# A change to a kernel

A Trainium2 kernel in raw Bass. Each change is traced through the code before it is run; then its result is given, and at the end why.

## The inputs

From the reference program:

~~~python
kernel_name = 'mk_adaln_d1_jaxref_r4_29dfa2'
~~~

The reference program's inputs, by name, type and shape:

~~~text
L0_attn_x: float32 [2, 2048, 256]
L0_attn_Wq: float32 [256, 1024]
L0_attn_bq: float32 [1024]
L0_attn_Wk: float32 [256, 1024]
L0_attn_bk: float32 [1024]
L0_attn_Wv: float32 [256, 1024]
L0_attn_bv: float32 [1024]
L0_attn_Wo: float32 [1024, 256]
L0_attn_bo: float32 [256]
L0_ffn_wqkv: float32 [2, 256, 1536]
L0_ffn_q_scale: float32 [2, 64]
L0_ffn_k_scale: float32 [2, 64]
L0_ffn_wo: float32 [2, 512, 256]
L0_ffn_ln_g: float32 [2, 256]
L0_ffn_ln_b: float32 [2, 256]
L0_ffn_w1: float32 [2, 256, 1364]
L0_ffn_b1: float32 [2, 1364]
L0_ffn_w2: float32 [2, 682, 256]
L0_ffn_b2: float32 [2, 256]
L0_c: float32 [2, 256]
L0_wmod: float32 [256, 1536]
~~~

## The kernel

This version passes the check below. Parts that the changes do not touch are left out, as marked.

~~~python
from contextlib import ExitStack
import numpy as np
import concourse.bass as bass
from concourse import mybir
F32 = mybir.dt.float32
F32R = mybir.dt.float32r
BF16 = mybir.dt.bfloat16
ALU = mybir.AluOpType
ACT = mybir.ActivationFunctionType
AX_X = mybir.AxisListType.X
P = 128
B, N, D = 2, 2048, 256
HALVES = D // P
T = 512
CHUNKS = N // T
EPS = 1e-5
HEADS, DH = 16, 64
PAIRS = HEADS // 2
KT = N // P
CP = CHUNKS // 2
STEPS = CP * KT
PRING = 4
# ... lines 23 to 28 left out
QK_ITEMS, V_ITEMS = CHUNKS, 4
# ... lines 30 to 32 left out
RING_MAX = KT * CHUNKS
TURN_PLACES = (2, 1)
RING_PAIR = 2 * (RING_MAX + CP) + sum(TURN_PLACES) + V_ITEMS + WO_ITEMS
ALL_PAIRS = B * PAIRS
COUPLES = RING_MAX // 2
# ... lines 38 to 41 left out
LAYERS, LHEADS, WIN = 2, 8, 128
INNER = LHEADS * DH
LPAIRS = LHEADS // 2
WINDOWS = N // WIN
# ... lines 46 to 48 left out
SLOTS = 4
# ... lines 50 to 60 left out
def shape_constants():
    f = np.float32
    eye = np.eye(P, dtype=f)
    half = np.arange(0, DH, 2, dtype=f)
# ... lines 65 to 82 left out
def adaln_block(nc, x, Wq, bq, Wk, bk, Wv, bv, Wo, bo, wqkv, q_scale, k_scale, wo, ln_g, ln_b, w1, b1, w2, b2,
            c_in, wmod, eye, rot, masks, out):
    ctx = ExitStack()
    with ctx, nc.allow_non_contiguous_dma(reason="small per-feature vectors, a feature a partition"):
        def sb(name, shape, dt=F32, at=ctx):
            return at.enter_context(nc.sbuf_tensor(name, shape, dt))
        def sem(name):
            return ctx.enter_context(nc.semaphore(name))
# ... lines 91 to 110 left out
        h_next = sb("h_next", [P, KT, D], at=turned)
        turned.close()
        wqkv_h = [sb(f"w{n}_h", [P, HALVES, T], F32R) for n in "qkv"]
        qk_sq = sb("qk_sq", [P, 2 * INNER])
        early = ExitStack()
        x_last = sb("x_last", [P, 4, D], at=early)
        early.close()
# ... lines 118 to 138 stand in the diff
        x_tail = sb("x_tail", [P, 12, D], at=att)
        st_sum = sb("st_sum", [P, KT], at=att)
        st_neg = sb("st_neg", [P, B, KT], at=att)
        st_ssq = sb("st_ssq", [P, B, KT], at=att)
        st_var = sb("st_var", [P, B, KT], at=att)
        st_rs = sb("st_rs", [P, B, KT], at=att)
        squares = [sb("squares", [P, 2, D], at=att), o_raw[0][:].rearrange("p (t d) -> p t d", d=D)]
# ... lines 146 to 202 left out
        psum = ctx.enter_context(nc.psum_tensor("psum", [P, 8, T], F32))
        QK_B, V_B, OL_B, NORM_AT = 4, 6, 7, 2
        S_BANK, O_BANK, M_BANK = 0, 4, 5
        id_in, c_raw, wm_in, bo_in = sem("id_in"), sem("c_raw"), sem("wm_in"), sem("bo_in")
        x0_in, x1_in = [sem(f"x0_in{q}") for q in range(QUADS)], sem("x1_in")
        sum_ok, neg_ok, sq_ok, var_ok, rs_ok, h0_ok = (sem(n) for n in ("sum_ok", "neg_ok", "sq_ok", "var_ok", "rs_ok", "h0_ok"))
        neg1_ok, sq1_ok, var1_ok, rs1_ok, h1_ok = (sem(n) for n in ("neg1_ok", "sq1_ok", "var1_ok", "rs1_ok", "h1_ok"))
        ht_full, ht_dve, ht_act = sem("ht_full"), sem("ht_dve"), sem("ht_act")
        vv_full, vv_ok, bo_full, gabo_ok, xt_full, xt_ok = (sem(n) for n in ("vv_full", "vv_ok", "bo_full", "gabo_ok", "xt_full", "xt_ok"))
        pm_full, pm_free, pm_turn, pm_neg = sem("pm_full"), sem("pm_free"), sem("pm_turn"), sem("pm_neg")
        cst = sem("cst")
        su_a, su_p, su_d = sem("su_a"), sem("su_p"), sem("su_d")
        bar = sem("bar")
        bar_left = sem("bar_left")
        ln_mu, ln_c, ln_sq, ln_var, ln_sd, ln_done = (sem("ln_" + s) for s in ("mu", "c", "sq", "var", "sd", "done"))
        ln_r = sem("ln_r")
        x_summed, sq_summed = sem("x_summed"), sem("sq_summed")
# ... lines 220 to 225 stand in the diff
        o_free, oT_ready = sem("o_free"), sem("oT_ready")
        mx_red, mrow = sem("mx_red"), sem("mrow")
        rcp_ok = sem("rcp_ok")
        ot_full, ot_tok = sem("ot_full"), sem("ot_tok")
        stored = [sem(f"stored{i}") for i in range(4)]
        mask_f_view = lp[:, 0:MASKS, :]
        tok_out = [lpT[:, i].rearrange("p s n -> p (s n)") for i in range(4)]
        lw_in, l1_in, msk_in, msk_ok = sem("lw_in"), sem("l1_in"), sem("msk_in"), sem("msk_ok")
        rot_ok, zp_ok = sem("rot_ok"), sem("zp_ok")
        hc_ok, qk_full, vl_full, sq_done, ss_done, rn_done = (sem(n) for n in ("hc_ok", "qk_full", "vl_full", "sq_done", "ss_done", "rn_done"))
        ru_done, rot_done, qkT_full, qkT_read, vl_read, pc_done = (sem(n) for n in ("ru_done", "rot_done", "qkT_full", "qkT_read", "vl_read", "pc_done"))
        ls_full, lneg_done, lexp_done, lrcp_done, lp_done = (sem(n) for n in ("ls_full", "lneg_done", "lexp_done", "lrcp_done", "lp_done"))
        lpT_full, lpT_read, ol_full, ol_read, lo_full, lo_read = (sem(n) for n in ("lpT_full", "lpT_read", "ol_full", "ol_read", "lo_full", "lo_read"))
        ag_full, gelu_done, ug_done, y_read = (sem(n) for n in ("ag_full", "gelu_done", "ug_done", "y_read"))
        hc_hi, wa_hi, wa_lo = sem("hc_hi"), sem("wa_hi"), sem("wa_lo")
        w_hi, w_lo, hn_hi, ug_hi, ug_lo, down_done = (sem(n) for n in ("w_hi", "w_lo", "hn_hi", "ug_hi", "ug_lo", "down_done"))
        fin_ok = sem("fin_ok")
# ... lines 243 to 245 left out
        GROUPS = STEPS // 2
        SUM0_GROUP = (KT + 5) // 2
        def max_places(outs):
            weight = [4] * (GROUPS - 1) + [0]
            weight[0] = 1
# ... lines 251 to 257 stand in the diff
            last = which == LAST
            maxima, projects = not (last and hh), not last
            outs = () if which == FIRST or hh else range(1, 1 + WO_ITEMS // 2)
            turns = range(TURN_GROUP, TURN_GROUP + TWINS) if which == BRIDGE and hh == 0 else ()
            placed = max_places([*outs, *turns])
            order = [("scores", 0), ("scores", 1)]
# ... lines 264 to 279 stand in the diff
                    if projects:
                        order += [("proj_qk", i) for i in range(QK_ITEMS)]
                order += [("values", 2 * g), ("values", 2 * g + 1)]
                if g == SUM0_GROUP:
                    order.append(("sum", 0))
            if projects and hh == 1:
                order += [("proj_v", i) for i in range(V_ITEMS)]
            order.append(("sum", 1))
            if last and hh:
                order += [("out", j) for j in range(WO_ITEMS)]
            return order
        def places(kind, j, hh):
            if kind == "turn":
# ... lines 293 to 299 stand in the diff
                rows = []
                for kind, j in head_order(which, hh):
                    rows.append((kind, j, r))
                    r += places(kind, j, hh)
                plans.append(rows)
            assert RING_PAIR % RING == 0 and BRIDGE_PLACES % RING == 0
            assert which == LAST or r == RING_PAIR + (BRIDGE_PLACES if which == BRIDGE else 0)
            return plans
        PLAN = [pair_plan(which) for which in (FIRST, MIDDLE, BRIDGE, LAST)]
# ... lines 309 to 314 stand in the diff
            return p * RING_PAIR + (BRIDGE_PLACES if behind else 0)
        ASIDE = {}
        for n, item in enumerate([("qk", i) for i in range(QK_ITEMS)] + [("v", i) for i in range(V_ITEMS)]
                                 + [("bo", i) for i in range(4)] + [("x", k) for k in range(2 * TWINS)]):
            ASIDE.setdefault(1 + n, []).append(item)
# ... lines 320 to 324 left out
        def phase_end(eng, phase):
            eng.drain().then_inc(bar, 1)
            eng.wait_ge(bar, 5 * (phase + 1))
            eng.sem_inc(bar_left, 1)
# ... lines 329 to 334 left out
        def sum_mean(pe, n, done):
            pe.wait_ge(ln_c, n + 1)
            pe.wait_ge(x_summed, done)
            pe.matmul(psum[:, 0, :], ones_ln[:], x_sum[:], start=True, stop=True).then_inc(ln_mu, 1)
        def sum_variance(pe, n, par, done):
            pe.wait_ge(sq_summed, done)
# ... lines 341 to 432 left out
        def weight_part(k, w1, w2):
# ... lines 434 to 436 left out
            lo, hi, size = W2_PARTS[k - len(W1_PARTS)]
# ... lines 438 to 442 left out
        def _(sp):
# ... lines 444 to 446 left out
            sp.dma_start(wmod_sb, wmod.rearrange("(h p) n -> p h n", p=P)).then_inc(wm_in, 16)
            for q in range(QUADS):
# ... lines 449 to 458 stand in the diff
            def load_wv(hp):
# ... lines 460 to 467 stand in the diff
            def free_head(p, hh):
                sp.wait_ge(pj_dup, head_index(p, hh) * QK_ITEMS + QK_ITEMS)
# ... lines 470 to 475 stand in the diff
                    else:
                        sp.wait_ge(ring_full, OFF_RING + rb + VALUES_READ)
# ... lines 478 to 481 left out
                if which != FIRST:
                    sp.wait_ge(ring_full, OFF_RING + rb + place(which, 0, "out") + 1)
# ... lines 484 to 489 stand in the diff
            load_wv(0)
            sp.dma_start(bo_t[:], bo.rearrange("(m p) -> p m", p=P)).then_inc(bo_in, 16)
            sp.dma_start(bv_t[:], bv.rearrange("(m p) -> p m", p=P)).then_inc(bo_in, 16)
# ... lines 493 to 499 stand in the diff
            with sp.Fori(1, PAIRS - 1) as hp:
                pair(hp, False, hp, hp + 1, MIDDLE)
            pair(PAIRS - 1, False, PAIRS - 1, 0, BRIDGE)
            pair(PAIRS, True, 0, 1, MIDDLE)
# ... lines 504 to 510 stand in the diff
            def load_attention(l):
                at_l = slice(l, l + 1) if isinstance(l, int) else bass.ds(l, 1)
# ... lines 513 to 516 left out
                for j, v in ((0, q_scale), (2, k_scale)):
                    row = v[at_l, :]
                    sp.dma_start(scales[:, j, :], row.broadcast_to([P, DH])).then_inc(lw_in, 16)
                    for o in range(2):
                        sp.dma_start(scales[:, j + 1, o * 32:(o + 1) * 32], row[:, (1 - o) * 32:(2 - o) * 32].broadcast_to([P, 32])).then_inc(lw_in, 16)
            def load_mlp(l):
                at_l = slice(l, l + 1)
                for h in range(HALVES):
                    src = w1[at_l, h * P:(h + 1) * P, :].rearrange("o p (j n) -> (o p) j n", j=2)
                    plain = HID - TWIN
                    for lo, hi, at in ((0, plain, 0), (plain, HID, 2 * plain)):
                        sp.dma_start(w1_l[:, h, at:at + 2 * (hi - lo)].rearrange("p (j n) -> p j n", j=2), src[:, :, lo:hi]).then_inc(l1_in, 16)
# ... lines 529 to 533 left out
                for dst, src in ((vec_g, ln_g), (vec_b, ln_b), (vec_b2, b2)):
                    sp.dma_start(dst[:], src[at_l, :].rearrange("o (h p) -> p (o h)", p=P)).then_inc(l1_in, 16)
                for j in range(2):
                    sp.dma_start(vec_b1[:, j, 0:FULL_TILES], b1[at_l, j * HID:j * HID + full].rearrange("o (k p) -> p (o k)", p=P)).then_inc(l1_in, 16)
                    for t in range(FULL_TILES, HT):
                        o, size = HID_TILES[t]
                        lo = gate_row(t) * j
                        sp.dma_start(vec_b1[lo:lo + size, j, t:t + 1], b1[at_l, j * HID + o:j * HID + o + size].rearrange("o p -> p o")).then_inc(l1_in, 16)
# ... lines 542 to 549 left out
            for t in range(B * KT):
                sp.wait_ge(ot_tok, t + 1)
                sp.dma_start(out[t // KT, t % KT * P:(t % KT + 1) * P, :], tok_out[t % 4]).then_inc(stored[t % 4], 16)
            for i in range(4):
                sp.wait_ge(stored[i], B * (4 * KT))
            sp.sem_inc(bar_left, 1)
            phase_end(sp, PH_STORE)
        @block.gpsimd
        def _(pool):
            pool.memset(ones_ln[:], 1.0 / D)
            pool.memset(ones[:], 1.0)
            pool.memset(epst[:], EPS)
# ... lines 562 to 569 stand in the diff
                at = slice(4 * q, 4 * q + 4)
                pool.tensor_tensor(st_rs[:, b, at], st_var[:, b, at], minus_half[:, 0:1].broadcast_to([P, 4]), ALU.pow).then_inc((rs_ok, rs1_ok)[b], 1)
            for q in range(QUADS):
                pool.wait_ge(var_ok, q + 1)
                inverse_deviation(0, q)
            for q in range(QUADS):
                at = slice(4 * q, 4 * q + 4)
                pool.wait_ge(sq1_ok, 4 * (q + 1))
                pool.tensor_scalar(st_var[:, 1, at], st_ssq[:, 1, at], 1.0 / D, EPS, ALU.mult, ALU.add).then_inc(var1_ok, 1)
# ... lines 579 to 585 left out
            def head_sums(G):
                for cp in range(CP):
                    for i, kt in enumerate(POOL_SEQ):
                        n = G * (CP * POOL_OPS) + OFF_POOL + cp * POOL_OPS + i
                        pool.wait_ge(pool_sum, n)
                        if kt == JOIN:
                            pool.wait_ge(dve_sum, G * (CP * DVE_OPS) + OFF_DVE + (cp + 1) * DVE_OPS)
                            pool.tensor_tensor(acc_p[cp][:], acc_p[cp][:], acc_d[cp][:], ALU.add).then_inc(pool_sum, 1)
                            continue
                        pool.wait_ge(exp_done, G * STEPS + cp * KT + kt + 1)
# ... lines 596 to 602 left out
            for l in range(LAYERS):
# ... lines 604 to 622 left out
                def pool_window(b, i, r):
                    n, left, part = n0 + b * WINDOWS + i * SLOTS + r, windows_left(b, i, r), split_part(b, i, r)
# ... lines 625 to 638 left out
                def shifted_sum(c):
                    pool.wait_ge(ln_mu, MLP_N[l] + c)
                    lo, hi = (xf[:, h, columns(c // CHUNKS, c % CHUNKS * T, T, shifted=h)] for h in range(HALVES))
# ... lines 642 to 657 left out
        def _(act):
            act.wait_ge(c_raw, 16 * HALVES)
            act.activation(csil[:], csil[:], ACT.Silu).then_inc(su_a, 1)
            for s, n in ((ln_sd, 1), (qkT_read, 1), (vl_read, 1), (lpT_read, ITEMS)):
                act.sem_inc(s, n)
            def centred_squares(b, q):
                for t in range(4):
# ... lines 665 to 667 left out
                    act.activation(squares[b][:, i % 2, :], x_quads[b][q][:, t, :], ACT.Square, bias=st_neg[:, b, i:i + 1], accum_out=st_ssq[:, b, i:i + 1]).then_inc((sq_ok, sq1_ok)[b], 1)
            def next_means(q):
                if q == 0:
                    act.wait_ge(x1_in, 16 * QUADS)
                for t in range(4):
# ... lines 673 to 675 left out
                    act.activation(copies[:, i % 2, :], x_quads[1][q][:, t, :], ACT.Copy, scale=-1.0 / D, accum_out=st_neg[:, 1, i:i + 1]).then_inc(neg1_ok, 1)
            def next_squares(q):
                act.wait_ge(neg1_ok, 4 * (q + 1))
# ... lines 679 to 691 stand in the diff
                for h in range(HALVES):
                    op = act.activation(xT[:, b, h, i * D:(i + 1) * D], psum[:, 1 + k % 3, h * D:(h + 1) * D], ACT.Identity, bias=gabo[:, b, h:h + 1])
# ... lines 694 to 698 left out
            for q in range(QUADS):
                act.wait_ge(ht_full, HALVES * q + 2)
                act.activation(hT[:, 1, q * T:(q + 1) * T], psum[:, HALVES * (q % 2) + 1, :], ACT.Identity, bias=mod[:, 1, 0:1], scale=mod[:, 3, 0:1]).then_inc(ht_act, 1)
            project(0, 0, 4)
            project(1, 1)
            for i in range(V_ITEMS):
                act.wait_ge(vv_full, i + 1)
                act.activation(vv[:, i * V_TILES:(i + 1) * V_TILES, :], psum[:, i, :].rearrange("p (t d) -> p t d", d=P), ACT.Copy).then_inc(vv_ok, 1)
# ... lines 707 to 709 left out
            act.wait_ge(gabo_ok, B)
# ... lines 711 to 714 left out
            def read_out(G, cp):
                act.wait_ge(pv_done, G * STEPS + OFF_S + (cp + 1) * KT)
                act.wait_ge(oT_ready, G * CP + cp + 1)
                act.activation(o_raw[cp][:], psum[:, O_BANK, :], ACT.Copy).then_inc(o_free, 1)
            def exps(G):
                for t in range(STEPS):
                    act.wait_ge(s_full, G * STEPS + t + 1)
                    act.wait_ge(pv_done, G * STEPS + OFF_S + t - PRING + 1)
                    cp, kt = divmod(t - PRING, KT)
# ... lines 724 to 743 left out
            for l in range(LAYERS):
# ... lines 745 to 761 left out
                def exp_item(n, it):
                    act.wait_ge(lneg_done, n * ITEMS + it + 1)
                    for h in range(IH):
                        hh = it * IH + h
                        op = act.activation(lp[:, hh, :], psum[:, 2 * it + h // 2, (h % 2) * 2 * WIN:(h % 2 + 1) * 2 * WIN], ACT.Exp,
                                            bias=lneg[:, hh:hh + 1], scale=1.0, accum_out=lsum[:, hh:hh + 1])
# ... lines 768 to 794 left out
                def act_window(b, i, r):
                    n, left, part = n0 + b * WINDOWS + i * SLOTS + r, windows_left(b, i, r), split_part(b, i, r)
# ... lines 797 to 841 left out
        def _(dve):
# ... lines 843 to 872 left out
            dve.tensor_copy(mod[:], psum[:, 0, 0:12 * B].rearrange("p (j b) -> p j b", b=B)).then_inc(su_d, 1)
            dve.wait_ge(su_d, 1)
            for j0 in (2, 8):
                dve.tensor_scalar(mod[:, j0:j0 + 2, :], mod[:, j0:j0 + 2, :], 1.0, None, ALU.add).then_inc(su_d, 1)
            dve.wait_ge(su_d, 3)
            for q in range(QUADS):
                dve.wait_ge(ht_full, HALVES * q + 1)
                dve.tensor_scalar(hT[:, 0, q * T:(q + 1) * T], psum[:, HALVES * (q % 2), :], mod[:, 2, 0:1], mod[:, 0, 0:1], ALU.mult, ALU.add).then_inc(ht_dve, 1)
# ... lines 881 to 884 left out
            dve.tensor_scalar(gsize[:], gsize[:], 0.25, None, ALU.max).then_inc(su_d, 1)
            dve.wait_ge(su_d, 6)
# ... lines 887 to 898 stand in the diff
                dve.wait_ge(su_d, 8)
                for b in range(B):
                    dve.tensor_tensor(gabo[:, b, :], mod[:, 4:6, b:b + 1].rearrange("p k o -> p (k o)"), bo_all[:], ALU.mult).then_inc(gabo_ok, 1)
            for i in range(QK_ITEMS):
# ... lines 903 to 919 stand in the diff
                return psum[:, M_BANK + i % RING, :]
# ... lines 921 to 935 stand in the diff
                for h in range(HALVES):
                    op = dve.tensor_scalar(hT[:, h, i * D:(i + 1) * D], ps[:, h * D:(h + 1) * D], mod[:, 2 + h, 1:2], mod[:, h, 1:2], ALU.mult, ALU.add)
                op.then_inc(ring_free, count)
            def add_sum(G, cp, j):
                kt = SUM_DVE[j]
                dve.wait_ge(exp_done, G * STEPS + cp * KT + kt + 1)
                if j:
                    dve.wait_ge(dve_sum, G * (CP * DVE_OPS) + OFF_DVE + cp * DVE_OPS + j)
                    dve.tensor_tensor(acc_d[cp][:], acc_d[cp][:], prob[kt % PRING][:], ALU.add).then_inc(dve_sum, 1)
                else:
                    dve.tensor_copy(acc_d[cp][:], prob[kt % PRING][:]).then_inc(dve_sum, 1)
            def normalise(G, rb, i, hh, cp):
                ps = ring_wait(rb, i)
                dve.reciprocal(ps, ps).then_inc(rcp_ok, 1)
                dve.wait_ge(rcp_ok, G * CP + cp + 1)
                dve.wait_ge(o_free, G * CP + cp + 2)
# ... lines 952 to 955 left out
                op.then_inc(ring_free, 1)
                dve.wait_ge(ring_free, OFF_RING + RING + rb + i + 1)
                dve.sem_inc(oT_ready, 1)
            def out_tile(b, rb, i, j):
                ps = ring_wait(rb, i)
                c, m = divmod(j, HALVES)
                xs = xT[:, b, m, c * T:(c + 1) * T]
                dve.scalar_tensor_tensor(xs, ps, mod[:, 4 + m, b:b + 1], xs, ALU.mult, ALU.add).then_inc(ring_free, 1)
            def pair(p, behind, b, which):
                rb = ring_base(p, behind)
                for hh in range(2):
# ... lines 967 to 975 stand in the diff
                            next_hidden(rb, r, j, places(kind, j, hh))
                        elif kind == "values":
                            cp, kt = divmod(j, KT)
                            if kt in SUM_DVE:
                                add_sum(G, cp, SUM_DVE.index(kt))
                        elif kind == "sum":
# ... lines 982 to 1006 left out
            for l in range(LAYERS):
# ... lines 1008 to 1014 left out
                def rotate_start(n, w):
# ... lines 1016 to 1024 left out
                    for a in range(2):
                        dve.tensor_tensor(u[:, a], qk[:, a], tab[:, a, 0:1, :].broadcast_to([P, LHEADS, DH]), ALU.mult)
                        for o in range(2):
                            dst, src = slice(o * 32, (o + 1) * 32), slice((1 - o) * 32, (2 - o) * 32)
# ... lines 1029 to 1067 left out
                def residual(n, at):
                    b, w = at
                    dve.wait_ge(lo_full, n + 1)
                    cols = columns(b, w * WIN, WIN)
                    dve.tensor_tensor(xf[:, :, cols], xf[:, :, cols], psum[:, OL_B, 0:HALVES * WIN].rearrange("p (h n) -> p h n", n=WIN), ALU.add).then_inc(lo_read, 1)
                def dve_window(b, i, r):
                    n, left = n0 + b * WINDOWS + i * SLOTS + r, windows_left(b, i, r)
# ... lines 1075 to 1148 left out
        def _(pe):
# ... lines 1150 to 1156 left out
            pe.sem_inc(ring_full, OFF_RING + WO_ITEMS)
            pe.sem_inc(pv_done, OFF_S)
            pe.sem_inc(ln_var, 2)
            pe.sem_inc(down_done, 3)
# ... lines 1161 to 1180 left out
                pe.wait_ge(ht_dve, q + 1)
            def ring_slot(rb, r):
                pe.wait_ge(ring_free, OFF_RING + rb + r + 1)
# ... lines 1184 to 1192 stand in the diff
                for t in range(V_TILES):
                    tt = i * V_TILES + t
                    for h in range(HALVES):
                        mm = pe.matmul(ps[:, t * P:(t + 1) * P], hT[:, h, tt * P:(tt + 1) * P], wv_p[:, h, :],
                                       start=(h == 0), stop=(h == HALVES - 1))
                return mm
            def proj_v(rb, r, i, use):
                ps = ring_slot(rb, r)
# ... lines 1201 to 1211 stand in the diff
                pe.transpose(ps[0:KT, 0:P], mx1[:], identf[:]).then_inc(ring_full, count)
            def turn_next(rb, r, i, count):
                ring_slot(rb, r)
                if i == 0:
                    pe.wait_ge(h1_ok, QUADS)
                turn_twin(M_BANK + r % RING, twin(h_quads[1], i)).then_inc(ring_full, count)
            def projected(G, items):
                pe.wait_ge(pj_dup, G * QK_ITEMS + items)
                pe.wait_ge(pj_dve, G * QK_ITEMS + items)
            def scores(G, s, t):
                cp, kt = divmod(t, KT)
# ... lines 1223 to 1233 stand in the diff
                if s == 0 and t == 0 and which != FIRST:
                    pe.wait_ge(ring_free, OFF_RING + RING + rb + VALUES_READ)
                pe.wait_ge(exp_done, G * STEPS + t + 1)
                if kt == 0:
                    pe.wait_ge(o_free, G * CP + cp + 1)
                for j in range(2):
                    mm = pe.matmul(psum[j * DH:(j + 1) * DH, O_BANK, :], vv[:, kt, s * DH:(s + 1) * DH],
                                   prob[t % PRING][:, j * T:(j + 1) * T], start=(kt == 0), stop=(kt == KT - 1))
                mm.then_inc(pv_done, 1)
            def sums(G, rb, r, cp):
                ps = ring_slot(rb, r)
                pe.wait_ge(pool_sum, G * (CP * POOL_OPS) + OFF_POOL + (cp + 1) * POOL_OPS)
                for j in range(2):
                    mm = pe.matmul(ps[j * DH:(j + 1) * DH], ones[:], acc_p[cp][:, j * T:(j + 1) * T], start=True, stop=True)
                mm.then_inc(ring_full, 1)
            def out_tile(G, rb, r, j, use):
                c, m = divmod(j, HALVES)
                ps = ring_slot(rb, r)
                if j == 0:
                    pe.wait_ge(wo_in, 16 * use)
                    pe.wait_ge(oT_ready, G * CP + CP + CP)
                pe.matmul(ps, wo_p[:, m * P:(m + 1) * P], oT[:, c * T:(c + 1) * T], start=True, stop=True).then_inc(ring_full, 1)
            def pair(p, behind, which):
                rb = ring_base(p, behind)
# ... lines 1258 to 1271 stand in the diff
                            sums(G, rb, r, j)
                        elif kind == "turn":
                            turn(G + 1, rb, r, TURN_PLACES[hh])
                        elif kind == "turn_h":
                            turn_next(rb, r, j, places(kind, j, hh))
                        elif kind == "proj_qk":
                            if j % 2 == 0:
                                pe.wait_ge(exp_done, G * STEPS + STEPS - 1 + j // 2)
                            if j == 0 and which == BRIDGE and hh == 0:
                                pe.wait_ge(ring_free, OFF_RING + RING + rb + place(BRIDGE, 0, "turn_h") + 2)
                            proj_qk(G + 2, s, j, p + 2)
                        elif kind == "proj_v":
                            proj_v(rb, r, j, p + 2)
                        elif kind == "out":
                            if tail:
                                out_tile(G, rb, r, j, p + 1)
                            else:
                                out_tile(G - 1, rb, r, j, p)
# ... lines 1290 to 1300 stand in the diff
                projected(1, i + 1)
                values_product(psum[:, i, :], i).then_inc(vv_full, 1)
            def out_bias(part):
                m, half = divmod(part, 2)
# ... lines 1305 to 1329 left out
            for k in range(COUPLES):
                first_maxima(k)
                for kind, j in ASIDE.get(k, ()):
                    if kind == "qk":
                        proj_qk(1, 1, j, 1)
                    elif kind == "v":
                        first_values(j)
                    elif kind == "bo":
                        out_bias(j)
                    elif kind == "x":
# ... lines 1340 to 1346 stand in the diff
            pair(0, False, FIRST)
            for p in range(1, PAIRS - 1):
                pair(p, False, MIDDLE)
            pair(PAIRS - 1, False, BRIDGE)
            for p in range(PAIRS, ALL_PAIRS - 1):
# ... lines 1352 to 1356 left out
            for l in range(LAYERS):
# ... lines 1358 to 1436 left out
                def pe_window(b, i, r):
                    n, left = n0 + b * WINDOWS + i * SLOTS + r, windows_left(b, i, r)
# ... lines 1439 to 1478 left out
                def down(m, t):
# ... lines 1480 to 1483 left out
                    for h in range(HALVES):
                        cols = slice(h * P, (h + 1) * P)
# ... lines 1486 to 1537 left out
~~~

## The check

Each version is built for the chip and then run in the instruction-level simulator with its race detector on. The run must end, and the outputs must be finite and agree with the reference within bounds. A version can fail by a data race, a semaphore race, a deadlock, NaN or inf, wrong values, a read of memory that it has not written, or a refusal by the build. The simulator fills memory that was never written with NaN and refuses most reads of bytes that still belong to an earlier tile.

## Change 1, to the kernel above

~~~diff
--- before.py
+++ after.py
@@ -118,21 +118,23 @@
         lnr = [sb(f"lnr{i}", [P, T]) for i in range(2)]
         att = ExitStack()
         hT = sb("hT", [P, HALVES, N], at=att)
-        qhh = [sb(f"qhh{s}", [P, N], F32R, at=att) for s in range(2)]
-        qlm = [sb(f"qlm{s}", [DH + 1, N], F32R, at=att) for s in range(2)]
-        klh = [sb(f"klh{s}", [P, N], F32R, at=att) for s in range(2)]
-        kh1 = [sb(f"kh1{s}", [DH + 1, N], F32R, at=att) for s in range(2)]
+        qh = [sb(f"qh{s}", [P, N // 2], F32R, at=att) for s in range(2)]
+        ql = [sb(f"ql{s}", [P, N // 2], F32R, at=att) for s in range(2)]
+        kh = [sb(f"kh{s}", [P, N], F32R, at=att) for s in range(2)]
+        kl = [sb(f"kl{s}", [P, N], F32R, at=att) for s in range(2)]
+        nm = [sb(f"nm{s}", [P, N // 2], F32R, at=att) for s in range(2)]
+        one = sb("one", [P, P], F32R, at=att)
         vv = sb("vv", [P, KT, P], at=att)
-        wqk_h = [sb(f"wqk{s}", [P, HALVES, P], at=att) for s in range(2)]
+        wqk_h = [sb(f"wqk{s}", [P, HALVES, 3 * DH], at=att) for s in range(2)]
         wv_p = sb("wv_p", [P, HALVES, P], at=att)
-        bqk_h = [sb(f"bqk{s}", [P, 1], at=att) for s in range(2)]
+        bqk_h = [sb(f"bqk{s}", [P, 2], at=att) for s in range(2)]
         wo_p = sb("wo_p", [P, D], at=att)
         prob = [sb(f"prob{i}", [P, 2 * T], at=att) for i in range(PRING)]
         acc_p = [sb(f"accp{i}", [P, 2 * T], at=att) for i in range(CP)]
         acc_d = [sb(f"accd{i}", [P, 2 * T], at=att) for i in range(CP)]
         o_raw = [sb(f"o_raw{i}", [P, T], at=att) for i in range(CP)]
         oT = sb("oT", [P, N], at=att)
-        mx4 = sb("mx4", [P, KT, CHUNKS], at=att)
+        mx4 = sb("mx4", [P, 2, KT // 2, CHUNKS], at=att)
         mx1 = sb("mx1", [P, KT], at=att)
         nmx = sb("nmx", [KT, P], F32R, at=att)
         wmod_sb = hT[:, :, 0:6 * D]
@@ -220,6 +222,7 @@
         w_in = [sem(f"w_in{s}") for s in range(2)]
         wo_in, wv_in = sem("wo_in"), sem("wv_in")
         pj_full, pj_hi, pj_dup, pj_dve = sem("pj_full"), sem("pj_hi"), sem("pj_dup"), sem("pj_dve")
+        kl_in = sem("kl_in")
         ring_full, ring_free = sem("ring_full"), sem("ring_free")
         s_full, exp_done, pv_done = sem("s_full"), sem("exp_done"), sem("pv_done")
         pool_sum, dve_sum = sem("pool_sum"), sem("dve_sum")
@@ -251,7 +254,7 @@
             weight[SUM0_GROUP + 1:SUM0_GROUP + 3] = [0, 2]
             for g in outs:
                 weight[g] = 3
-            return [-(-RING_MAX * sum(weight[:g + 1]) // sum(weight)) for g in range(GROUPS)]
+            return [-(-COUPLES * sum(weight[:g + 1]) // sum(weight)) for g in range(GROUPS)]
         FIRST, MIDDLE, BRIDGE, LAST = 0, 1, 2, 3
         TURN_GROUP = 1 + WO_ITEMS // 2
         def head_order(which, hh):
@@ -264,16 +267,16 @@
             for g in range(GROUPS):
                 upto = placed[g] if maxima else 0
                 done = (placed[g - 1] if g else 0) if maxima else 0
-                tiles = [("max", j) for j in range(done, upto)]
+                couples = [("max", k) for k in range(done, upto)]
+                head = couples[:-1][:1]
+                middle = couples[1:-1]
+                tail = couples[-1:]
                 if g in outs:
-                    tiles += [("out", 2 * (g - 1)), ("out", 2 * (g - 1) + 1)]
+                    tail += [("out", 2 * (g - 1)), ("out", 2 * (g - 1) + 1)]
                 if g in turns:
-                    tiles.append(("turn_h", g - TURN_GROUP))
-                n = len(tiles)
-                cut0 = (n + 1) // 3
-                cut1 = cut0 + n // 3
+                    tail.append(("turn_h", g - TURN_GROUP))
                 if g + 1 < GROUPS:
-                    order += tiles[:cut0] + [("scores", 2 * g + 2)] + tiles[cut0:cut1] + [("scores", 2 * g + 3)] + tiles[cut1:]
+                    order += head + [("scores", 2 * g + 2)] + middle + [("scores", 2 * g + 3)] + tail
                 else:
                     if maxima:
                         order.append(("turn", 0))
@@ -293,7 +296,9 @@
                 return TURN_PLACES[hh]
             if kind == "turn_h":
                 return 2 if j == TWINS - 1 else 1
-            return int(kind in ("max", "sum", "out", "proj_v"))
+            if kind == "max":
+                return 2
+            return int(kind in ("sum", "out", "proj_v"))
         def pair_plan(which):
             plans, r = [], WO_ITEMS if which == FIRST else 0
             for hh in range(2):
@@ -309,6 +314,10 @@
         VALUES_READ = -1
         def place(which, hh, kind):
             return [r for k, _, r in PLAN[which][hh] if k == kind][-1]
+        def half(e):
+            return slice(e * DH, (e + 1) * DH)
+        def couple_columns(i):
+            return slice(i // 2 * T, (i // 2 + 1) * T)
         def head_index(p, hh):
             return p * 2 + hh
         def ring_base(p, behind):
@@ -449,10 +458,11 @@
                 sp.dma_start(x_quads[0][q], x[0, q * T:(q + 1) * T, :].rearrange("(t p) d -> p t d", p=P)).then_inc(x0_in[q], 16)
             def load_head(hexpr, s):
                 cols = slice(hexpr * DH, hexpr * DH + DH) if isinstance(hexpr, int) else bass.ds(hexpr * DH, DH)
-                for w, lo in ((Wq, 0), (Wk, DH)):
-                    sp.dma_start(wqk_h[s][:, :, lo:lo + DH], w[:, cols].rearrange("(h p) n -> p h n", p=P)).then_inc(w_in[s], 16)
-                sp.dma_start(bqk_h[s][0:DH, :], bq[cols].rearrange("(p o) -> p o", o=1)).then_inc(w_in[s], 16)
-                sp.dma_start(bqk_h[s][DH:P, :], bk[cols].rearrange("(p o) -> p o", o=1)).then_inc(w_in[s], 16)
+                for i, w in enumerate((Wq, Wk, Wq)):
+                    sp.dma_start(wqk_h[s][:, :, i * DH:(i + 1) * DH], w[:, cols].rearrange("(h p) n -> p h n", p=P)).then_inc(w_in[s], 16)
+                for e in range(2):
+                    sp.dma_start(bqk_h[s][half(e), e:e + 1], bq[cols].rearrange("(p o) -> p o", o=1)).then_inc(w_in[s], 16)
+                    sp.dma_start(bqk_h[s][half(1 - e), e:e + 1], bk[cols].rearrange("(p o) -> p o", o=1)).then_inc(w_in[s], 16)
             def load_wo(hp):
                 rows = slice(hp * P, hp * P + P) if isinstance(hp, int) else bass.ds(hp * P, P)
                 sp.dma_start(wo_p[:], Wo[rows, :]).then_inc(wo_in, 16)
@@ -460,8 +470,14 @@
                 cols = slice(hp * P, hp * P + P) if isinstance(hp, int) else bass.ds(hp * P, P)
                 sp.dma_start(wv_p[:], Wv[:, cols].rearrange("(h p) n -> p h n", p=P)).then_inc(wv_in, 16)
             def store_max(s):
-                sp.dma_start(qlm[s][DH:DH + 1, :].bitcast(F32).rearrange("o (t p) -> o t p", p=P),
-                             nmx[:].bitcast(F32)).then_inc(mrow, 16)
+                for e in range(2):
+                    sp.dma_start(nm[s][e * DH:e * DH + 1, :].bitcast(F32).rearrange("o (t p) -> o t p", p=P),
+                                 nmx[e * (KT // 2):(e + 1) * (KT // 2), :].bitcast(F32)).then_inc(mrow, 16)
+            def double_low(G, s):
+                sp.wait_ge(pj_dve, G * QK_ITEMS + QK_ITEMS)
+                for e in range(2):
+                    to, src = (kl[s][half(o), :].bitcast(F32).rearrange("p (c e n) -> p c e n", e=2, n=T)[:, :, e, :] for o in (e, 1 - e))
+                    sp.dma_start(to, src).then_inc(kl_in, 16)
             def store_turned(rb, at, s):
                 sp.wait_ge(ring_free, OFF_RING + RING + rb + at + 1)
                 store_max(s)
@@ -470,6 +486,7 @@
                 sp.wait_ge(pj_dve, head_index(p, hh) * QK_ITEMS + QK_ITEMS)
             def pair(p, behind, hp, following, which):
                 rb = ring_base(p, behind)
+                double_low(head_index(p, 1), 1)
                 if which != LAST:
                     if which == FIRST:
                         sp.wait_ge(vv_full, V_ITEMS)
@@ -484,6 +501,7 @@
                 load_wo(hp)
                 store_turned(rb, place(which, 0, "turn"), 1)
                 if which != LAST:
+                    double_low(head_index(p + 1, 0), 0)
                     store_turned(rb, place(which, 1, "turn"), 0)
             load_head(0, 0)
             load_head(1, 1)
@@ -493,7 +511,9 @@
             sp.dma_start(wo_all, Wo.rearrange("(k p) n -> p k n", p=P)).then_inc(bo_in, 16)
             for q in range(QUADS):
                 sp.dma_start(x_quads[1][q], x[1, q * T:(q + 1) * T, :].rearrange("(t p) d -> p t d", p=P)).then_inc(x1_in, 16)
-            sp.sem_inc(mrow, 16)
+            sp.sem_inc(mrow, 32)
+            double_low(0, 0)
+            sp.wait_ge(cst, 3)
             sp.wait_ge(pm_neg, 1)
             store_max(0)
             pair(0, False, 0, 1, FIRST)
@@ -504,7 +524,8 @@
             with sp.Fori(1, PAIRS - 1) as hp:
                 pair(hp + PAIRS, True, hp, hp + 1, MIDDLE)
             pair(ALL_PAIRS - 1, True, PAIRS - 1, None, LAST)
-            sp.wait_ge(mrow, 16 + 16 * HEADS * B)
+            sp.wait_ge(mrow, 32 + 32 * HEADS * B)
+            sp.wait_ge(kl_in, 32 * HEADS * B)
             sp.sem_inc(bar_left, 1)
             phase_end(sp, PH_ATT)
             sp.dma_start(mask_f_view, masks).then_inc(msk_in, 16)
@@ -562,8 +583,12 @@
             pool.memset(minus_half[:], -0.5).then_inc(cst, 1)
             pool.wait_ge(cst, 1)
             for s in range(2):
-                pool.memset(kh1[s][DH:DH + 1, :].bitcast(F32), 1.0).then_inc(cst, 1)
-            pool.wait_ge(cst, 3)
+                pool.memset(nm[s][:].bitcast(F32), 0.0).then_inc(cst, 1)
+            pool.memset(one[:].bitcast(F32), 0.0).then_inc(cst, 1)
+            pool.wait_ge(cst, 4)
+            for e in range(2):
+                pool.memset(one[e * DH:e * DH + 1, :].bitcast(F32), 1.0).then_inc(cst, 1)
+            pool.wait_ge(cst, 6)
             pool.sem_inc(pool_sum, OFF_POOL)
             pool.sem_inc(ug_lo, 2)
             def inverse_deviation(b, q):
@@ -679,13 +704,14 @@
                 centred_squares(1, q)
             def project(G, s, bank=S_BANK):
                 for i in range(QK_ITEMS):
-                    cols = slice(i * T, (i + 1) * T)
+                    e, cols = i % 2, slice(i * T, (i + 1) * T)
+                    q, k = half(e), half(1 - e)
                     ps = psum[:, bank + i, :]
                     act.wait_ge(pj_full, G * QK_ITEMS + i + 1)
-                    act.activation(qhh[s][0:DH, cols], ps[0:DH], ACT.Identity, bias=bqk_h[s][0:DH, 0:1])
-                    act.activation(klh[s][DH:P, cols], ps[DH:P], ACT.Identity, bias=bqk_h[s][DH:P, 0:1]).then_inc(pj_hi, 1)
+                    act.activation(qh[s][q, couple_columns(i)], ps[q], ACT.Identity, bias=bqk_h[s][q, e:e + 1])
+                    act.activation(kh[s][k, cols], ps[k], ACT.Identity, bias=bqk_h[s][k, e:e + 1]).then_inc(pj_hi, 1)
                     act.wait_ge(pj_hi, G * QK_ITEMS + i + 1)
-                    act.activation(qhh[s][DH:P, cols], qhh[s][0:DH, cols], ACT.Copy).then_inc(pj_dup, 1)
+                    act.activation(kh[s][q, cols], kh[s][k, cols], ACT.Copy).then_inc(pj_dup, 1)
             def read_input(k):
                 act.wait_ge(xt_full, k + 1)
                 b, i = divmod(k, TWINS)
@@ -887,12 +913,12 @@
             dve.scalar_tensor_tensor(gview, gsign[:], -1.0, gsize[:], ALU.add, ALU.mult).then_inc(su_d, 1)
             dve.wait_ge(su_d, 7)
             def proj_qk(G, s, i, bank=S_BANK):
-                cols = slice(i * T, (i + 1) * T)
+                e, cols, pair_cols = i % 2, slice(i * T, (i + 1) * T), couple_columns(i)
+                q, k = half(e), half(1 - e)
                 ps = psum[:, bank + i, :]
                 dve.wait_ge(pj_hi, G * QK_ITEMS + i + 1)
-                dve.tensor_copy(kh1[s][0:DH, cols], klh[s][DH:P, cols])
-                dve.scalar_tensor_tensor(qlm[s][0:DH, cols], ps[0:DH], bqk_h[s][0:DH, 0:1], qhh[s][0:DH, cols], ALU.add, ALU.subtract)
-                dve.scalar_tensor_tensor(klh[s][0:DH, cols], ps[DH:P], bqk_h[s][DH:P, 0:1], klh[s][DH:P, cols], ALU.add, ALU.subtract).then_inc(pj_dve, 1)
+                dve.scalar_tensor_tensor(ql[s][q, pair_cols], ps[q], bqk_h[s][q, e:e + 1], qh[s][q, pair_cols], ALU.add, ALU.subtract)
+                dve.scalar_tensor_tensor(kl[s][k, cols], ps[k], bqk_h[s][k, e:e + 1], kh[s][k, cols], ALU.add, ALU.subtract).then_inc(pj_dve, 1)
             def out_bias():
                 dve.wait_ge(bo_full, 1)
                 dve.tensor_tensor(bo_all[:], psum[:, 0, 0:HALVES], bo_t[:], ALU.add).then_inc(su_d, 1)
@@ -903,17 +929,17 @@
                 proj_qk(0, 0, i, 4)
             for k in range(COUPLES):
                 dve.wait_ge(pm_full, k + 1)
-                qt, c = divmod(2 * k, CHUNKS)
+                qt, c = divmod(k, CHUNKS)
                 at = 4 + 2 * (k % 2)
-                dve.tensor_reduce(mx4[:, qt, c:c + 2], psum[:, at:at + 2, :], AX_X, ALU.max).then_inc(pm_free, 1)
+                dve.tensor_reduce(mx4[:, :, qt, c], psum[:, at:at + 2, :], AX_X, ALU.max).then_inc(pm_free, 1)
                 if k in P1_READ:
                     proj_qk(1, 1, P1_READ.index(k))
                 if k == BO_READ:
                     out_bias()
             dve.wait_ge(pm_free, COUPLES)
-            dve.tensor_reduce(mx1[:], mx4[:], AX_X, ALU.max).then_inc(mx_red, 1)
+            dve.tensor_reduce(mx1[:].rearrange("p (e t) -> p e t", e=2), mx4[:], AX_X, ALU.max).then_inc(mx_red, 1)
             dve.wait_ge(pm_turn, 1)
-            dve.wait_ge(mrow, 16)
+            dve.wait_ge(mrow, 32)
             dve.tensor_scalar(nmx[:], psum[0:KT, 4, 0:P], -1.0, None, ALU.mult).then_inc(pm_neg, 1)
             def ring_wait(rb, i):
                 dve.wait_ge(ring_full, OFF_RING + rb + i + 1)
@@ -921,15 +947,17 @@
             def proj_v(rb, r, i):
                 ps = ring_wait(rb, r)
                 dve.tensor_copy(vv[:, i * V_TILES:(i + 1) * V_TILES, :], ps.rearrange("p (t d) -> p t d", d=P)).then_inc(ring_free, 1)
-            def max_tile(rb, i, j):
-                ps = ring_wait(rb, i)
-                dve.tensor_reduce(mx4[:, j // CHUNKS, j % CHUNKS:j % CHUNKS + 1], ps, AX_X, ALU.max).then_inc(ring_free, 1)
+            def max_couple(rb, r, k):
+                qt, c = divmod(k, CHUNKS)
+                for e in range(2):
+                    ps = ring_wait(rb, r + e)
+                    dve.tensor_reduce(mx4[:, e, qt, c:c + 1], ps, AX_X, ALU.max).then_inc(ring_free, 1)
             def max_all(rb, r):
                 dve.wait_ge(ring_free, OFF_RING + RING + rb + r)
-                dve.tensor_reduce(mx1[:], mx4[:], AX_X, ALU.max).then_inc(mx_red, 1)
+                dve.tensor_reduce(mx1[:].rearrange("p (e t) -> p e t", e=2), mx4[:], AX_X, ALU.max).then_inc(mx_red, 1)
             def max_neg(G, rb, r, count):
                 ps = ring_wait(rb, r)
-                dve.wait_ge(mrow, G * 16 + 16)
+                dve.wait_ge(mrow, G * 32 + 32)
                 dve.tensor_scalar(nmx[:], ps[0:KT, 0:P], -1.0, None, ALU.mult).then_inc(ring_free, count)
             def next_hidden(rb, r, i, count):
                 ps = ring_wait(rb, r)
@@ -967,9 +995,9 @@
                     G, s = head_index(p, hh), hh
                     for kind, j, r in PLAN[which][hh]:
                         if kind == "max":
-                            max_tile(rb, r, j)
-                            if j == RING_MAX - 1:
-                                max_all(rb, r + 1)
+                            max_couple(rb, r, j)
+                            if j == COUPLES - 1:
+                                max_all(rb, r + 2)
                         elif kind == "turn":
                             max_neg(G + 1, rb, r, TURN_PLACES[hh])
                         elif kind == "turn_h":
@@ -1184,9 +1212,10 @@
                 return psum[:, M_BANK + r % RING, :]
             def proj_qk(G, s, i, use, bank=S_BANK):
                 if i == 0:
-                    pe.wait_ge(w_in[s], 64 * use)
+                    pe.wait_ge(w_in[s], 112 * use)
+                e = i % 2
                 for h in range(HALVES):
-                    mm = pe.matmul(psum[:, bank + i, :], wqk_h[s][:, h, :], hT[:, h, i * T:(i + 1) * T],
+                    mm = pe.matmul(psum[:, bank + i, :], wqk_h[s][:, h, e * DH:e * DH + P], hT[:, h, i * T:(i + 1) * T],
                                    start=(h == 0), stop=(h == HALVES - 1))
                 mm.then_inc(pj_full, 1)
             def values_product(ps, i):
@@ -1201,11 +1230,13 @@
                 if i == 0:
                     pe.wait_ge(wv_in, 16 * use)
                 values_product(ps, i).then_inc(ring_full, 1)
-            def max_tile(rb, r, s, j):
-                qt, c = divmod(j, CHUNKS)
-                ps = ring_slot(rb, r)
-                pe.matmul(ps, qhh[s][:, qt * P:(qt + 1) * P], klh[s][:, c * T:(c + 1) * T],
-                          start=True, stop=True).then_inc(ring_full, 1)
+            def couple_product(banks, s, k):
+                qt, c = divmod(k, CHUNKS)
+                for e in range(2):
+                    mm = pe.matmul(banks[e], qh[s][half(e), qt * P:(qt + 1) * P], kh[s][half(e), c * T:(c + 1) * T], start=True, stop=True)
+                return mm
+            def max_couple(rb, r, s, k):
+                couple_product([ring_slot(rb, r + e) for e in range(2)], s, k).then_inc(ring_full, 2)
             def turn(G, rb, r, count):
                 ps = ring_slot(rb, r)
                 pe.wait_ge(mx_red, G + 1)
@@ -1223,11 +1254,12 @@
                 if t >= 2:
                     pe.wait_ge(exp_done, G * STEPS + t - 1)
                 keys = slice(kt * P, (kt + 1) * P)
-                for j in range(2):
-                    cols = slice((2 * cp + j) * T, (2 * cp + j + 1) * T)
-                    ps = psum[:, S_BANK + 2 * (t % 2) + j, :]
-                    pe.matmul(ps, klh[s][:, keys], qhh[s][:, cols], start=True, stop=False)
-                    mm = pe.matmul(ps, kh1[s][:, keys], qlm[s][:, cols], start=False, stop=True)
+                cols = slice(cp * T, (cp + 1) * T)
+                parts = ((one[:], nm[s]), (kh[s][:, keys], qh[s]), (kl[s][:, keys], qh[s]), (kh[s][:, keys], ql[s]))
+                for n, (left, right) in enumerate(parts):
+                    for e in range(2):
+                        mm = pe.matmul(psum[:, S_BANK + 2 * (t % 2) + e, :], left[half(e)], right[half(e), cols],
+                                       start=(n == 0), stop=(n == len(parts) - 1))
                 mm.then_inc(s_full, 1)
             def values(G, rb, s, t, which):
                 cp, kt = divmod(t, KT)
@@ -1258,14 +1290,15 @@
                 for hh in range(2):
                     G, s = head_index(p, hh), hh
                     tail = which == LAST and hh == 1
-                    pe.wait_ge(mrow, G * 16 + 32)
+                    pe.wait_ge(mrow, G * 32 + 64)
+                    pe.wait_ge(kl_in, G * 32 + 32)
                     for kind, j, r in PLAN[which][hh]:
                         if kind == "scores":
                             if j < 2 and not tail:
                                 projected(G + 1, 2 * j + 2)
                             scores(G, s, j)
                         elif kind == "max":
-                            max_tile(rb, r, 1 - s, j)
+                            max_couple(rb, r, 1 - s, j)
                         elif kind == "values":
                             values(G, rb, s, j, which)
                         elif kind == "sum":
@@ -1290,11 +1323,7 @@
             def first_maxima(k):
                 if k >= 2:
                     pe.wait_ge(pm_free, k - 1)
-                qt, c = divmod(2 * k, CHUNKS)
-                for j in range(2):
-                    mm = pe.matmul(psum[:, 4 + 2 * (k % 2) + j, :], qhh[0][:, qt * P:(qt + 1) * P], klh[0][:, (c + j) * T:(c + j + 1) * T],
-                                   start=True, stop=True)
-                mm.then_inc(pm_full, 1)
+                couple_product([psum[:, 4 + 2 * (k % 2) + e, :] for e in range(2)], 0, k).then_inc(pm_full, 1)
             def first_values(i):
                 if i == 0:
                     pe.wait_ge(wv_in, 16)
@@ -1340,7 +1369,7 @@
                         turn_input(j)
             pe.wait_ge(mx_red, 1)
             pe.transpose(psum[0:KT, 4, 0:P], mx1[:], identf[:]).then_inc(pm_turn, 1)
-            pe.wait_ge(cst, 3)
+            pe.wait_ge(cst, 6)
             pe.wait_ge(gabo_ok, B)
             pe.wait_ge(xt_ok, 2 * TWINS)
             pe.sem_inc(bar_left, 1)
~~~

### Trace

**Step 1. Hunks in order.**
- SBUF: `qh`, `ql`, `nm` `[P, N // 2]`; `kh`, `kl` `[P, N]`; `one` `[P, P]`; `wqk_h` 192 columns; `bqk_h` 2 columns; `mx4` `[P, 2, 8, 4]`.
- New semaphore `kl_in`.
- `max_places` counts `COUPLES`; `head_order` places couples; `places("max")` is 2; helpers `half` and `couple_columns`.
- SP: `load_head` issues 7 DMAs; `store_max` 2 DMAs on `mrow`; new `double_low`, 2 DMAs on `kl_in`; final waits change.
- Pool: memsets of `nm` and `one`, `cst` up to 6.
- ACT `project`; DVE `proj_qk`, the maxima, `mrow` multiples of 32.
- PE: `w_in` 112, `couple_product`, `max_couple`, four-part `scores`, waits on `mrow`, `kl_in` and `cst`.

**Step 2. Space.** The old operands took 4 × 2 × 8 KiB = 64 KiB a partition. The new ones take 8 + 8 + 16 + 16 + 8 + 0.5 = 56.5 KiB, and `wqk_h` adds 1 KiB. The total shrinks, so no sum is needed.

**Step 3. Weights and halves.** For e=0 the columns 0:128 are Wq, Wk; for e=1 the columns 64:192 are Wk, Wq. So q lands on `half(e)` and k on `half(1 - e)`. The biases match: `bqk_h[s][half(e), e:e + 1]` is bq and `half(1 - e)` is bk. There are 3 + 4 DMAs, and 7 × 16 = 112 equals `112 * use`. DVE's two SBUF inputs, the bias and `qh` or `kh`, start at the same partition. PSUM supplies only one input.

**Step 4. Is every half of kh and kl written?** ACT writes `kh` on k, then copies it to q after waiting on `pj_hi`. DVE writes `kl` only on `half(1 - e)` of chunk i. In `double_low`, `for o in (e, 1 - e)` gives the destination `half(e)` and the source `half(1 - e)` for chunks of parity e. The missing halves are exactly those filled, provided that the DMAs have landed.

**Step 5. Maxima.** With k from 0 to 31, `divmod(k, CHUNKS)` gives qt 0..7 and c 0..3. k=0 gives (0,0), k=17 gives (4,1), k=31 gives (7,3). `mx4[:, e, qt, c]` reduces to `mx1` column e*8+qt, which transposes into `nmx` row e*8+qt. `store_max` moves rows 0:8 to partition 0 and 8:16 to partition 64 of `nm`. `qh` column qt*128 on half e is the same query. The order agrees.

**Step 6. Ring places.** 32 couples of 2 places make 64, which is RING_MAX, so the plan still sums to 147 and the assert holds. In `head_order`, one couple gives only a tail, two give head and tail, four give 1/2/1; none is lost. The last weight is 0, so the final group drops nothing. `max_couple` needs two free places: at place r it asks for freed count r-1. Of a preceding couple at r-2 and r-1, DVE need only have freed the first. Those places were filled by one `then_inc(ring_full, 2)`, so no cycle forms. `max_all(rb, r + 2)` waits for both last reductions.

**Step 7. Row tiles and PSUM.** Do rows 0:64 and 64:128 meet in one bank? `couple_product` and `scores` use a separate bank for each e, and the four accumulating parts keep that bank. The Trainium skill's PSUM page forbids only different row tiles in one bank at the same time. The increment on the last matmul covers the earlier ones, because the TensorE page states that matmuls complete in program order.

**Step 8. Constants.** `one` is zero except rows 0 and 64, and `nm` is zero except its stored rows. Pool increments `cst` to 1, then 2 and 3 for `nm`, 4 for `one`, 5 and 6 for its rows. SP waits for 3 before `store_max(0)`; PE waits for 6 before the pairs. Both waits cover what they need.

**Step 9. mrow.** It starts at 32, and head 0's store brings it to 64. `max_neg(1, ...)` waits for 64 before overwriting `nmx`, and the store for head 1 follows that write through `ring_free`. So the two DMAs of head G are complete before any of head G+1 starts. PE's `G * 32 + 64` can be met by only one set of increments.

**Step 10. kl_in.** Does the same separation exist here? SP issues `double_low(0, 0)`, then waits on `cst` and `pm_neg`, stores the maxima, and enters `pair(0, ...)`. Its first line is `double_low(head_index(p, 1), 1)`, which waits for `pj_dve` 8 and issues two more DMAs on `kl_in`. PE at head 0 waits `pe.wait_ge(kl_in, G * 32 + 32)`, that is 32.

None of the SP waits depends on the first two DMAs: `pm_neg` comes from maxima that read `qh` and `kh`, never `kl`; `pj_dve` 8 comes from head 1's projection in the aside items, before any score. So four DMAs, worth 64, may be in flight when PE waits for 32. One increment set from head 0 and one from head 1 meet it.

**Step 11. Does a later trip order them?** For p=3, heads 6 and 7: `double_low(6, 0)` is issued in SP's pair 2 after head 6's projection. Then come `store_turned` for place(1, "turn") and SP's pair 3, which starts with `double_low(7, 1)`, waiting for `pj_dve` 32. Head 7 is projected by `proj_qk(G + 2, ...)` with G=5 at the end of pair 2, before PE reaches pair 3's wait `kl_in` ≥ 6*32+32 = 224.

The maxima of head 6 again read no `kl`. So head 7's increments are not ordered after the wait for 224. Head 8's DMAs likewise start after the projection at the end of head 6, before PE's wait for 256. Every head but the last shares the fault.

**Step 12. Could the SP queue itself order them?** The Trainium skill's DMA page says completion is not FIFO per issuing engine, and that two DMAs in flight on one semaphore can meet a wait before the earlier has landed. It asks for one semaphore per in-flight slot. `w_in` is split by s; `kl_in` is not. The missed ordering also exposes `kl` to a read before the copy lands, but as a consequence of the ambiguous wait.

**Step 13. Remaining places.** Overwriting `kl[s]`: the projection matmul follows the scores in PE order, and `pj_full` leads through ACT and DVE to the DMA, so that reuse is ordered. Totals: 1 + 16 + 15 = 32 calls, giving 1024, which equals `32 * HEADS * B`. `double_low`'s new waits on `pj_dve` concern projections whose weights SP loaded earlier, so they close no cycle in the printed lines. The first maxima's projection wait is in lines left out.

**Step 14. Weighing.** Layout, arithmetic, ring and space hold. The one fault is `kl_in`: increments of two successive heads can meet the same PE wait, with no ordering between them. Timing will probably let the earlier copies land first, so values may well be right, but the race detector should refuse the wait. The forecast is a semaphore race.

Verdict before the run: it fails with a semaphore race (chance of passing: 14 in 100).

### Result

The version failed with a semaphore race.

~~~text
SemaphoreRace: PE (I-19513) waits for semaphore $156 kl_in >= 32, which can be met by SP (I-84) (incremented it to 16), SP (I-85) (incremented it to 32) and also by SP (I-91) (incremented it to 48), SP (I-92) (incremented it to 64): on hardware the wait may pass after either.
~~~

## Trying a fix

Step 10 found this fault: SP's I-84 and I-85 are head 0's `double_low` copies, I-91 and I-92 head 1's, and all four raise `kl_in`, so the PE wait for 32 is ambiguous. Each parity `s` needs its own semaphore, because serialising the copies would add waits that the data does not need.

~~~diff
--- before.py
+++ after.py
@@ -223,5 +223,5 @@
         wo_in, wv_in = sem("wo_in"), sem("wv_in")
         pj_full, pj_hi, pj_dup, pj_dve = sem("pj_full"), sem("pj_hi"), sem("pj_dup"), sem("pj_dve")
-        kl_in = sem("kl_in")
+        kl_in = [sem(f"kl_in{s}") for s in range(2)]
         ring_full, ring_free = sem("ring_full"), sem("ring_free")
         s_full, exp_done, pv_done = sem("s_full"), sem("exp_done"), sem("pv_done")
@@ -478,5 +478,5 @@
                 for e in range(2):
                     to, src = (kl[s][half(o), :].bitcast(F32).rearrange("p (c e n) -> p c e n", e=2, n=T)[:, :, e, :] for o in (e, 1 - e))
-                    sp.dma_start(to, src).then_inc(kl_in, 16)
+                    sp.dma_start(to, src).then_inc(kl_in[s], 16)
             def store_turned(rb, at, s):
                 sp.wait_ge(ring_free, OFF_RING + RING + rb + at + 1)
@@ -526,5 +526,6 @@
             pair(ALL_PAIRS - 1, True, PAIRS - 1, None, LAST)
             sp.wait_ge(mrow, 32 + 32 * HEADS * B)
-            sp.wait_ge(kl_in, 32 * HEADS * B)
+            for s in range(2):
+                sp.wait_ge(kl_in[s], 32 * ALL_PAIRS)
             sp.sem_inc(bar_left, 1)
             phase_end(sp, PH_ATT)
@@ -1292,5 +1293,5 @@
                     tail = which == LAST and hh == 1
                     pe.wait_ge(mrow, G * 32 + 64)
-                    pe.wait_ge(kl_in, G * 32 + 32)
+                    pe.wait_ge(kl_in[s], p * 32 + 32)
                     for kind, j, r in PLAN[which][hh]:
                         if kind == "scores":
~~~

Head G is use `p + 1` of its parity, so PE waits for `p * 32 + 32`. The next copies on that semaphore belong to head G + 2. They wait through `pj_dve` for its projection, which PE issues after the wait at head G. Each parity ends at 32 * 16 = 512. One more semaphore should fit. The main risk is a second fault hidden by the first, such as the first maxima's projection wait in left-out lines. Chance of passing: 83 in 100.

The patched version passed the check.

The pass confirms that a semaphore per parity removes the race and that no second fault stood behind it in the simulator; the patched version was not run on a chip. The patch cures the fault and adds no order: the copies of two successive heads may still overlap, and no part of the change is given up. No other printed place needs mending, since `w_in` was already split and `mrow` is held apart by its waits.

## Why change 1 failed

The rule is the message's: one count must not be reachable by two sets of increments that nothing orders. A later set is safe when it is ordered after the wait, or after the increments that the wait counted. Before the change no DMA filled a low part: DVE wrote it and counted it on `pj_dve`, in program order, and `projected` waited for that.

A chip can be harmed: the Trainium skill's DMA page measured stale data from such a wait, and `scores` could read `kl` before the copy lands.

The trace in hindsight. The trace's forecast was right, and by the true cause. Step 10 decided it.

Two wordings are false. Step 7: "forbids only different row tiles in one bank"; the PSUM page also forbids two different engines on one bank and quadrant at once. Step 11: head 8's DMAs start "before PE's wait for 256"; they are merely unordered with it, and may start before or after.

Step 6's 147 and its freed counts rest on `WO_ITEMS`, `RING` and `OFF_RING`, defined in left-out lines. Step 13 leaves the first maxima's wait unseen.

The pass of the patched version, which keeps the layout, ring, `mrow` and `cst` lines, settles those doubts for the simulator. That the later even heads shared the fault is likely, but no run stopped at one of them.

To carry over. When a change adds DMAs that fill alternating buffers and count on one semaphore, check whether the next buffer's DMAs are ordered after the consumer's wait for the current one, or after the increments that this wait counts, as those on `mrow` are. If they are ordered after neither, add such an order or give each buffer its own semaphore, and then check that the reuse two turns later is ordered in one of these two ways.
